# Final residual add moved from a Pool elementwise instruction to an accumulating DMA into the `t_pm` ring, with the store, the buffers and the semaphores around it reworked

A Trainium2 kernel in raw Bass, reviewed for correctness before it was run.

## The reference

~~~python
import numpy as np
import jax
import jax.numpy as jnp
def _softmax(x, axis=-1):
    return jax.nn.softmax(x, axis=axis)
def _gelu(x):
    return jax.nn.gelu(x, approximate=True)
def _silu(x):
    return jax.nn.silu(x)
def _sigmoid(x):
    return jax.nn.sigmoid(x)
def _layernorm(x, axis=-1, eps=1e-5):
    m = jnp.mean(x, axis=axis, keepdims=True)
    v = jnp.var(x, axis=axis, keepdims=True)
    return (x - m) / jnp.sqrt(v + eps)
def _scatter_add(tgt, idx, src, axis=0):
    return tgt.at[idx].add(src)
def _segment_sum(src, seg, n):
    return jax.ops.segment_sum(src, seg, n)
kernel_name = 'mk_metaformer_d1_conv_nchw96_209364'
def setup_inputs(seed: int = 0):
    np.random.seed(seed)
    _w = jnp.asarray
    def _rec_inputs():
        import jax
        import jax.numpy as jnp
        _gk = jax.random.key(seed)
        x = -0.0003483 + 1 * jax.random.normal(jax.random.fold_in(_gk, 1), (16, 96, 96, 96), jnp.float32)
        return x
    x = _rec_inputs()
    def _L0_conv_setup():
        import jax, jax.numpy as jnp
        import numpy as np
        K = 3
        def _unfold(x, k):
            n, c, H, W = x.shape
            Lh, Lw = (H // k, W // k)
            p = x.reshape(n, c, Lh, k, Lw, k)
            p = p.transpose(0, 2, 4, 1, 3, 5)
            return p.reshape(n, Lh * Lw, c, k, k)
        def _fold(p, n, Lh, Lw, ch, k):
            p = p.reshape(n, Lh, Lw, ch, k, k)
            p = p.transpose(0, 3, 1, 4, 2, 5)
            return p.reshape(n, ch, Lh * k, Lw * k)
        def _forward(x, w_mask, w_i1, b_i1, w_i2, b_i2, w_l1, b_l1, w_l2, b_l2, w_conv):
            n, c, H, W = x.shape
            k = K
            Lh, Lw = (H // k, W // k)
            L = Lh * Lw
            NL = n * L
            patches = _unfold(x, k).reshape(NL, c, k, k)
            x_norm = jnp.sqrt((patches ** 2).sum(axis=1))
            w_norm = jnp.sqrt((w_mask ** 2).sum(axis=1))
            y = jnp.einsum('ncij,vc->nvij', patches, w_mask)
            y = y / (x_norm[:, None] * w_norm[None, :, None, None])
            flat = y.reshape(NL, -1)
            idx = jnp.argmax(flat, axis=1)
            max_sim = jnp.take_along_axis(flat, idx[:, None], axis=1)
            max_ch = idx // (k * k)
            max_col = idx % (k * k)
            sim_map_max = jnp.take_along_axis(y, jnp.broadcast_to(max_ch[:, None, None, None], (NL, 1, k, k)), axis=1).reshape(NL, k * k)
            x_flat = patches.reshape(NL, c, k * k)
            max_act = jnp.take_along_axis(x_flat, jnp.broadcast_to(max_col[:, None, None], (NL, c, 1)), axis=2)[:, :, 0]
            vc_vec = w_mask[max_ch]
            integrate = max_act * max_sim + vc_vec * (1.0 - max_sim)
            inp = jnp.concatenate([integrate, sim_map_max], axis=1)
            h = jax.nn.leaky_relu(inp @ w_i1.T + b_i1, 0.2)
            vcs = jnp.tanh(h @ w_i2.T + b_i2)
            h1 = jax.nn.relu(vcs @ w_l1.T + b_l1)
            h2 = h1 @ w_l2.T + b_l2
            h2 = h2.reshape(NL, c // k, k, k)
            out_p = jnp.einsum('ncij,oc->noij', h2, w_conv)
            return _fold(out_p, n, Lh, Lw, c, k)
        key = jax.random.key(seed)
        ks = jax.random.split(key, 12)
        n, ch, res, k, vc = (16, 96, 96, 3, 512)
        c_in = ch // k
        l1_out = c_in * k * k
        s = 0.05
        return {'x': jax.random.normal(ks[0], (n, ch, res, res), jnp.float32), 'w_mask': jax.random.normal(ks[1], (vc, ch), jnp.float32) * s, 'w_i1': jax.random.normal(ks[2], (ch * 3, ch + k * k), jnp.float32) * s, 'b_i1': jnp.zeros((ch * 3,), jnp.float32), 'w_i2': jax.random.normal(ks[3], (ch, ch * 3), jnp.float32) * s, 'b_i2': jnp.zeros((ch,), jnp.float32), 'w_l1': jax.random.normal(ks[4], (l1_out // 2, ch), jnp.float32) * s, 'b_l1': jnp.zeros((l1_out // 2,), jnp.float32), 'w_l2': jax.random.normal(ks[5], (l1_out, l1_out // 2), jnp.float32) * s, 'b_l2': jnp.zeros((l1_out,), jnp.float32), 'w_conv': jax.random.normal(ks[6], (ch, c_in), jnp.float32) * s}
    _L0_conv_all = _L0_conv_setup()
    _L0_conv_in = {k: v for k, v in _L0_conv_all.items() if k in ('w_mask', 'w_i1', 'b_i1', 'w_i2', 'b_i2', 'w_l1', 'b_l1', 'w_l2', 'b_l2', 'w_conv', )}
    del _L0_conv_all
    def _L0_ffn_setup():
        import jax, jax.numpy as jnp
        import numpy as np
        def _float_quantize(x, exp_bits, man_bits):
            bias = 2 ** (exp_bits - 1) - 1
            _, e = jnp.frexp(x)
            e = e - 1
            e = jnp.maximum(e, 1 - bias)
            scale = jnp.exp2((e - man_bits).astype(x.dtype))
            q = jnp.round(x / scale) * scale
            max_val = jnp.asarray((2.0 - 2.0 ** (-man_bits)) * 2.0 ** bias, x.dtype)
            q = jnp.where(jnp.abs(q) > max_val, jnp.sign(q) * jnp.inf, q)
            return jnp.where(x == 0, jnp.zeros_like(x), q)
        EXP_MUL, MAN_MUL = (5, 2)
        EXP_ACC, MAN_ACC = (5, 10)
        q_mul = lambda x: _float_quantize(x, EXP_MUL, MAN_MUL)
        q_acc = lambda x: _float_quantize(x, EXP_ACC, MAN_ACC)
        def _qlinear(x, W, b):
            y = q_acc(jnp.einsum('bsk,nk->bsn', q_mul(x), q_mul(W)))
            return q_acc(y + q_mul(b))
        key = jax.random.key(seed)
        ks = jax.random.split(key, 5)
        n_embd, hidden = (96, 4 * 96)
        B, S = (16, 4096)
        s_in = 1.0 / np.sqrt(n_embd)
        s_h = 1.0 / np.sqrt(hidden)
        return {'x': jax.random.normal(ks[0], (B, S, n_embd), jnp.float32), 'W1': jax.random.normal(ks[1], (hidden, n_embd), jnp.float32) * s_in, 'b1': jax.random.normal(ks[2], (hidden,), jnp.float32) * s_in, 'W2': jax.random.normal(ks[3], (n_embd, hidden), jnp.float32) * s_h, 'b2': jax.random.normal(ks[4], (n_embd,), jnp.float32) * s_h}
    _L0_ffn_all = _L0_ffn_setup()
    _L0_ffn_in = {k: v for k, v in _L0_ffn_all.items() if k in ('W1', 'b1', 'W2', 'b2', )}
    del _L0_ffn_all
    return {
        "x": x,
        "L0_conv_w_mask": _L0_conv_in["w_mask"],
        "L0_conv_w_i1": _L0_conv_in["w_i1"],
        "L0_conv_b_i1": _L0_conv_in["b_i1"],
        "L0_conv_w_i2": _L0_conv_in["w_i2"],
        "L0_conv_b_i2": _L0_conv_in["b_i2"],
        "L0_conv_w_l1": _L0_conv_in["w_l1"],
        "L0_conv_b_l1": _L0_conv_in["b_l1"],
        "L0_conv_w_l2": _L0_conv_in["w_l2"],
        "L0_conv_b_l2": _L0_conv_in["b_l2"],
        "L0_conv_w_conv": _L0_conv_in["w_conv"],
        "L0_ffn_W1": _L0_ffn_in["W1"],
        "L0_ffn_b1": _L0_ffn_in["b1"],
        "L0_ffn_W2": _L0_ffn_in["W2"],
        "L0_ffn_b2": _L0_ffn_in["b2"],
    }
def reference(x, L0_conv_w_mask, L0_conv_w_i1, L0_conv_b_i1, L0_conv_w_i2, L0_conv_b_i2, L0_conv_w_l1, L0_conv_b_l1, L0_conv_w_l2, L0_conv_b_l2, L0_conv_w_conv, L0_ffn_W1, L0_ffn_b1, L0_ffn_W2, L0_ffn_b2):
    import jax
    import jax.numpy as jnp
    def _L0_conv_ref(x, w_mask, w_i1, b_i1, w_i2, b_i2, w_l1, b_l1, w_l2, b_l2, w_conv):
        import jax, jax.numpy as jnp
        import numpy as np
        K = 3
        def _unfold(x, k):
            n, c, H, W = x.shape
            Lh, Lw = (H // k, W // k)
            p = x.reshape(n, c, Lh, k, Lw, k)
            p = p.transpose(0, 2, 4, 1, 3, 5)
            return p.reshape(n, Lh * Lw, c, k, k)
        def _fold(p, n, Lh, Lw, ch, k):
            p = p.reshape(n, Lh, Lw, ch, k, k)
            p = p.transpose(0, 3, 1, 4, 2, 5)
            return p.reshape(n, ch, Lh * k, Lw * k)
        def _forward(x, w_mask, w_i1, b_i1, w_i2, b_i2, w_l1, b_l1, w_l2, b_l2, w_conv):
            n, c, H, W = x.shape
            k = K
            Lh, Lw = (H // k, W // k)
            L = Lh * Lw
            NL = n * L
            patches = _unfold(x, k).reshape(NL, c, k, k)
            x_norm = jnp.sqrt((patches ** 2).sum(axis=1))
            w_norm = jnp.sqrt((w_mask ** 2).sum(axis=1))
            y = jnp.einsum('ncij,vc->nvij', patches, w_mask)
            y = y / (x_norm[:, None] * w_norm[None, :, None, None])
            flat = y.reshape(NL, -1)
            idx = jnp.argmax(flat, axis=1)
            max_sim = jnp.take_along_axis(flat, idx[:, None], axis=1)
            max_ch = idx // (k * k)
            max_col = idx % (k * k)
            sim_map_max = jnp.take_along_axis(y, jnp.broadcast_to(max_ch[:, None, None, None], (NL, 1, k, k)), axis=1).reshape(NL, k * k)
            x_flat = patches.reshape(NL, c, k * k)
            max_act = jnp.take_along_axis(x_flat, jnp.broadcast_to(max_col[:, None, None], (NL, c, 1)), axis=2)[:, :, 0]
            vc_vec = w_mask[max_ch]
            integrate = max_act * max_sim + vc_vec * (1.0 - max_sim)
            inp = jnp.concatenate([integrate, sim_map_max], axis=1)
            h = jax.nn.leaky_relu(inp @ w_i1.T + b_i1, 0.2)
            vcs = jnp.tanh(h @ w_i2.T + b_i2)
            h1 = jax.nn.relu(vcs @ w_l1.T + b_l1)
            h2 = h1 @ w_l2.T + b_l2
            h2 = h2.reshape(NL, c // k, k, k)
            out_p = jnp.einsum('ncij,oc->noij', h2, w_conv)
            return _fold(out_p, n, Lh, Lw, c, k)
        return _forward(x, w_mask, w_i1, b_i1, w_i2, b_i2, w_l1, b_l1, w_l2, b_l2, w_conv)
    def _L0_ffn_ref(x, W1, b1, W2, b2):
        import jax, jax.numpy as jnp
        import numpy as np
        def _float_quantize(x, exp_bits, man_bits):
            bias = 2 ** (exp_bits - 1) - 1
            _, e = jnp.frexp(x)
            e = e - 1
            e = jnp.maximum(e, 1 - bias)
            scale = jnp.exp2((e - man_bits).astype(x.dtype))
            q = jnp.round(x / scale) * scale
            max_val = jnp.asarray((2.0 - 2.0 ** (-man_bits)) * 2.0 ** bias, x.dtype)
            q = jnp.where(jnp.abs(q) > max_val, jnp.sign(q) * jnp.inf, q)
            return jnp.where(x == 0, jnp.zeros_like(x), q)
        EXP_MUL, MAN_MUL = (5, 2)
        EXP_ACC, MAN_ACC = (5, 10)
        q_mul = lambda x: _float_quantize(x, EXP_MUL, MAN_MUL)
        q_acc = lambda x: _float_quantize(x, EXP_ACC, MAN_ACC)
        def _qlinear(x, W, b):
            y = q_acc(jnp.einsum('bsk,nk->bsn', q_mul(x), q_mul(W)))
            return q_acc(y + q_mul(b))
        h = jax.nn.relu(_qlinear(x, W1, b1))
        y = _qlinear(h, W2, b2)
        return y
    def _gn(v, G=32, eps=1e-5):
        B_, C_, H_, W_ = v.shape
        g = v.reshape(B_, G, C_ // G, H_, W_)
        m = jnp.mean(g, axis=(2, 3, 4), keepdims=True)
        s = jnp.var(g, axis=(2, 3, 4), keepdims=True)
        return ((g - m) / jnp.sqrt(s + eps)).reshape(v.shape)
    def _ln_c(v, eps=1e-6):
        m = jnp.mean(v, axis=1, keepdims=True)
        s = jnp.var(v, axis=1, keepdims=True)
        return (v - m) / jnp.sqrt(s + eps)
    def _ln_t(v, eps=1e-5):
        m = jnp.mean(v, axis=-1, keepdims=True)
        s = jnp.var(v, axis=-1, keepdims=True)
        return (v - m) / jnp.sqrt(s + eps)
    def _to_tokens(v):
        B_, C_, H_, W_ = v.shape
        return v.reshape(B_, C_, H_ * W_).transpose(0, 2, 1)
    def _from_tokens(t, like):
        B_, C_, H_, W_ = like.shape
        return t.transpose(0, 2, 1).reshape(B_, C_, H_, W_)
    x = x + _L0_conv_ref(_ln_c(x), L0_conv_w_mask, L0_conv_w_i1, L0_conv_b_i1, L0_conv_w_i2, L0_conv_b_i2, L0_conv_w_l1, L0_conv_b_l1, L0_conv_w_l2, L0_conv_b_l2, L0_conv_w_conv)
    t = _to_tokens(x)
    t = t + _L0_ffn_ref(_ln_t(t), L0_ffn_W1, L0_ffn_b1, L0_ffn_W2, L0_ffn_b2)
    x = _from_tokens(t, x)
    return x
_drawn_inputs = setup_inputs
def setup_inputs(seed=0):
    import zlib
    import numpy as np
    out = dict(_drawn_inputs(seed))
    spreads = {'L0_conv_b_i1': (0.0, 0.33),
     'L0_conv_b_i2': (0.0, 0.268),
     'L0_conv_b_l1': (0.0, 0.1),
     'L0_conv_b_l2': (0.0, 0.1)}
    factors = {}
    for name, (base, spread) in spreads.items():
        noise = np.random.default_rng([zlib.crc32(name.encode()), seed]).standard_normal(out[name].shape)
        drawn = base * np.exp(spread * noise) if base else spread * noise
        out[name] = jnp.asarray(drawn.astype(out[name].dtype))
    for name, factor in factors.items():
        out[name] = (out[name] * factor).astype(out[name].dtype)
    return out
~~~

## The kernel before

This version passed the check below.

Parts that the change does not touch are left out, as marked.

~~~python
from contextlib import ExitStack
import concourse.bass as bass
from concourse import mybir
ALU = mybir.AluOpType
ACT = mybir.ActivationFunctionType
AX_X = mybir.AxisListType.X
F32 = mybir.dt.float32
F32R = mybir.dt.float32r
F16 = mybir.dt.float16
F8 = mybir.dt.float8e5
I32 = mybir.dt.int32
U32 = mybir.dt.uint32
P = 128
C = 96
J = 9
V = 512
NH = 3
H1 = 144
HA = 112
HB = H1 - HA
CC = 32
HID = 384
JC = J * C
JP = J * P
JM = JC + J + 1
HALF = [(0, 5), (5, 9)]
GROUPS = [(0, 2), (2, 4), (4, 6), (6, 8), (8, 9)]
NG = len(GROUPS)
NC = 9
TOK = JP // 3
QUARTIC = (-0.6773455142974854, 0.9603146314620972, -3.18097186088562, 2.961082935333252)
LOAD, SPLIT, MATCH, SELECT, PICK, MIX, INPUT, HIDDEN, CONV, NORM, FFN, FFN2, STORE = range(13)
RING = 8
def build(nc, x_cm, x_pm, w_mask, w_i1t, b_i1, w_i2t, b_i2, w_l1t, b_l1, w_l2, b_l2, w_convt,
          w_1t, b_1, w_2t, b_2, out):
    NT = x_cm.shape[0]
    SLOTS = NT + STORE
    x_rows = x_pm.rearrange("t p (j c) -> (t p j) c", c=C)
    with ExitStack() as ctx:
        def sb(name, shape, dt=F32):
            return ctx.enter_context(nc.sbuf_tensor(name, shape, dt))
        def sem(name):
            return ctx.enter_context(nc.semaphore(name))
        proto_rows = nc.dram_tensor("proto_rows", [V, 2 * C], F32, kind="Internal").ap()
        y_ps = [ctx.enter_context(nc.psum_tensor(f"y_ps{b}", [P, 2, 512], F32)) for b in range(2)]
        bank = [ctx.enter_context(nc.psum_tensor(f"bank{b}", [P, 512], F32)) for b in range(4)]
# ... lines 47 to 77 left out
        f2_q = sb("f2_q", [P, NH, C], F8)
        f2_w = sb("f2_w", [P, NH, C], F16)
        f2_bf = sb("f2_bf", [P, C])
        f2_bq = sb("f2_bq", [P, C], F8)
        f2_b = sb("f2_b", [P, J, C], F16)
        wst = sb("wst", [P, 4, 6])
        wmv = sb("wmv", [P, 4, 2])
        wss = sb("wss", [P, 4])
        wrs = sb("wrs", [P, 4])
        wtmp = sb("wtmp", [P, 4])
        wtmp2 = sb("wtmp2", [P, 4])
        xc = [sb(f"xc{b}", [C, JP]) for b in range(2)]
        xh = [sb(f"xh{b}", [C, JP], F32R) for b in range(2)]
        xl = [sb(f"xl{b}", [C, JP], F32R) for b in range(2)]
        xp = [sb(f"xp{b}", [P, JC]) for b in range(RING)]
        best_y = [sb(f"best_y{b}", [P, J]) for b in range(2)]
        stats = [sb(f"stats{b}", [P, J, 6]) for b in range(2)]
        m_dif = sb("m_dif", [P, J])
        m_sq = sb("m_sq", [P, J])
        x_sums = [sb(f"x_sums{b}", [P, J, 2]) for b in range(RING)]
        mean_t = [sb(f"mean_t{b}", [P, J]) for b in range(2)]
        sq_junk = sb("sq_junk", [P, JC])
        va = [sb(f"va{b}", [P, 4 * J]) for b in range(2)]
        ra = [sb(f"ra{b}", [P, 4 * J]) for b in range(RING)]
        eps = sb("eps", [P, 2 * J])
        r_t = sb("r_t", [P, 4 * J])
        r_u = sb("r_u", [P, 4 * J])
        r_v = sb("r_v", [P, 4 * J])
        r1 = sb("r1", [P, 4 * J])
        cosj = sb("cosj", [P, J])
        top = [sb(f"top{b}", [P, 8]) for b in range(4)]
        top_j = sb("top_j", [P, 8], U32)
        one_j = sb("one_j", [P, J])
        junk_mean = sb("junk_mean", [P, J])
        junk_rstd = sb("junk_rstd", [P, J])
        x_index = [sb(f"x_index{b}", [P, 1], U32) for b in range(2)]
        sel_mean = [sb(f"sel_mean{b}", [P, 1]) for b in range(2)]
        sel_rstd = [sb(f"sel_rstd{b}", [P, 1]) for b in range(2)]
        xsel = [sb(f"xsel{b}", [P, C]) for b in range(2)]
        xn = [sb(f"xn{b}", [P, C]) for b in range(4)]
        xnt = sb("xnt", [C, P])
        top_v = sb("top_v", [P, 8])
        w_index = [sb(f"w_index{b}", [P, 8], U32) for b in range(2)]
        wsel = [sb(f"wsel{b}", [P, 2 * C]) for b in range(2)]
        prod = sb("prod", [P, JC])
        t_dev = [sb(f"t_dev{b}", [P, JC]) for b in range(2)]
        simraw = sb("simraw", [P, J])
        rest = [sb(f"rest{b}", [P, 1]) for b in range(2)]
        wterm = sb("wterm", [P, C])
        mix_in = [sb(f"mix_in{b}", [P, C + J + 1]) for b in range(2)]
        mix_t = sb("mix_t", [C + J + 1, P])
        hid = sb("hid", [C, NH * P])
        vcs = sb("vcs", [C + 1, P])
        h1f = sb("h1f", [HA + 1, 2, P])
        h1h = sb("h1h", [HA + 1, 2, P], F32R)
        h1l = sb("h1l", [HA + 1, P], F32R)
        t_pm = [sb(f"t_pm{b}", [P, JC]) for b in range(RING)]
        tq = [sb(f"tq{b}", [P, JC], F16) for b in range(2)]
        tqt = [sb(f"tqt{b}", [C, JP], F16) for b in range(2)]
        y16 = sb("y16", [P, NH, 3, TOK + 8], F16)
        h16 = sb("h16", [P, NH, J, P + 8], F16)
        h8 = [sb(f"h8{b}", [P, NH, JP], F8) for b in range(2)]
        z16 = sb("z16", [P, JC], F16)
        zb = sb("zb", [P, JC], F16)
        o_pm = [sb(f"o_pm{b}", [P, JC]) for b in range(2)]
        s_mask = sem("prototypes_loaded")
        s_setup = sem("setup_loaded")
        s_pool0 = sem("pool_constants")
        s_dve0 = sem("dve_constants")
        s_comb = sem("comb_copied")
        s_apart = sem("waits_apart")
        s_pe0 = sem("pe_constants")
        s_tab = sem("proto_rows_stored")
        s_xc = [sem(f"xc_loaded{b}") for b in range(2)]
        s_xp = [sem(f"xp_loaded{b}") for b in range(RING)]
        s_xh = sem("xh_ready")
        s_xl = sem("xl_ready")
        s_y = sem("y_filled")
        s_yd = sem("y_drained")
        s_dve = sem("dve_step")
        s_xi = sem("x_index_ready")
        s_xg = [sem(f"xsel_gathered{b}") for b in range(2)]
        s_xn = sem("xn_ready")
        s_xnf = sem("xnt_filled")
        s_xnt = sem("xnt_ready")
        s_ys = sem("ysel_filled")
        s_wi = sem("w_index_ready")
        s_wg = [sem(f"wsel_gathered{b}") for b in range(2)]
        s_pr = sem("prod_ready")
        s_prd = sem("prod_used")
        s_mi = sem("mix_in_ready")
        s_mf = sem("mix_t_filled")
        s_mt = sem("mix_t_ready")
        s_i1 = sem("i1_filled")
        s_hid = sem("hid_ready")
        s_i2 = sem("i2_filled")
        s_vcs = sem("vcs_ready")
        s_l1 = sem("l1_filled")
        s_h1h = sem("h1h_ready")
        s_h1l = sem("h1l_ready")
        s_h1s = sem("h1h_low_part_ready")
        s_cv = sem("conv_filled")
        s_t = sem("t_ready")
        s_mean = sem("mean_t_ready")
        s_sq = sem("sq_t_ready")
        s_rest = sem("rest_ready")
        s_wt = sem("wterm_ready")
        s_rt = sem("root_ready")
        s_dev = sem("t_dev_ready")
        s_tq = sem("tq_ready")
        s_tf = sem("tqt_filled")
        s_tt = sem("tqt_ready")
        s_f1 = sem("ffn1_filled")
        s_y16 = sem("y16_ready")
        s_h16 = sem("h16_ready")
        s_h8 = sem("h8_ready")
        s_f2 = sem("ffn2_filled")
        s_z = sem("z16_ready")
        s_zb = sem("zb_ready")
        s_o = sem("out_ready")
        s_os = [sem(f"out_stored{b}") for b in range(2)]
        block = ctx.enter_context(nc.Block())
        class Run:
            def __init__(self, eng):
                self.eng = eng
            def live(self, s, stage):
                return 0 <= s - stage < NT
            def wait(self, sem, value):
                if value > 0:
                    self.eng.wait_ge(sem, value)
            def landed(self, sems, t):
                n = len(sems)
                self.wait(sems[t % n], 16 * (t // n + 1))
            def apart(self):
                self.eng.sem_inc(s_apart, 1)
            def slots(self, body):
                for s in range(SLOTS):
                    body(s)
        class Steps:
            def __init__(self, run, n):
                self.run, self.n, self.kept = run, n, {}
            def done(self, name, ins):
                ins.then_inc(s_dve, 1)
                self.n += 1
                self.kept[name] = self.n
            def need(self, name):
                self.run.wait(s_dve, self.kept[name])
        N_SETUP = 22
        POOL_A = 5
        POOL0 = 14
        N_DVE0 = 13
        @block.sync
        def _(sp):
            sp.dma_start(proto[:, :, 0:C], w_mask.rearrange("(p q) c -> p q c", q=4)).then_inc(s_mask, 16)
            for dst, src in [
                (i1_w[0:C + J, :], w_i1t), (i1_w[C + J:C + J + 1, :], b_i1),
                (i2_w[:], w_i2t.rearrange("(q k) n -> k q n", q=NH)), (i2_b[:], b_i2),
            ]:
                sp.dma_start(dst, src).then_inc(s_setup, 16)
            sp.wait_ge(s_pool0, 2)
            sp.dma_start(l1_w[0:C, 0, 0:HA], w_l1t[:, 0:HA]).then_inc(s_setup, 16)
            sp.dma_start(l1_w[C:C + 1, 0, 0:HA], b_l1[:, 0:HA]).then_inc(s_setup, 16)
            for i in range(3):
                sp.dma_start(l1_w[0:C, 1, HB * i:HB * (i + 1)], w_l1t[:, HA:]).then_inc(s_setup, 16)
                sp.dma_start(l1_w[C:C + 1, 1, HB * i:HB * (i + 1)], b_l1[:, HA:]).then_inc(s_setup, 16)
            sp.wait_ge(s_dve0, 1)
            sp.dma_start(proto_rows.rearrange("(p q) c -> p q c", q=4), proto[:]).then_inc(s_tab, 16)
            run = Run(sp)
            def slot(s):
                if run.live(s, LOAD):
                    t = s
                    run.wait(s_xh, t - 1)
                    run.wait(s_xl, t - 1)
                    sp.dma_start(xc[t % 2][:], x_cm[t]).then_inc(s_xc[t % 2], 16)
                if run.live(s, SPLIT):
                    t = s - SPLIT
                    run.wait(s_t, 2 * (t - RING + 1))
                    sp.dma_start(xp[t % RING][:], x_pm[t]).then_inc(s_xp[t % RING], 16)
                if run.live(s, STORE):
                    t = s - STORE
                    run.wait(s_o, t + 1)
                    sp.dma_start(out[t], o_pm[t % 2][:]).then_inc(s_os[t % 2], 16)
            run.slots(slot)
            for b in range(2):
                sp.wait_ge(s_os[b], 16 * (NT // 2))
            sp.wait_ge(s_tab, 16)
        @block.gpsimd
        def _(pool):
            done = [0]
            def step(ins):
                ins.then_inc(s_pool0, 1)
                done[0] += 1
                pool.wait_ge(s_pool0, done[0])
            step(pool.memset(l1_w[:], 0.0))
            step(pool.memset(l1_w[C:C + 1, 0, HA:], 1.0))
            step(pool.memset(ident[:], 0.0))
            step(pool.affine_select(out=ident[:], in_=ident[:], compare_op=ALU.not_equal, fill=1.0, base=0,
                                    pattern=[[-1, P]], channel_multiplier=1))
            step(pool.memset(comb[:], 0.0))
            assert done[0] == POOL_A
            step(pool.iota(iota_i[:, 0:J], pattern=[[1, J]], base=0, channel_multiplier=0))
            step(pool.iota(iota_i[:, J:], pattern=[[JP, NT]], base=0, channel_multiplier=J))
            for b in range(2):
                step(pool.memset(mix_in[b][:, C + J:], 1.0))
                step(pool.memset(tq[b][:], 0.0))
            for b in range(2):
                step(pool.memset(va[b][:], 1.0))
            step(pool.memset(vcs[C:C + 1, :], 1.0))
            assert done[0] == POOL0
            pool.wait_ge(s_tab, 16)
            run = Run(pool)
            def gather_x(s):
                if run.live(s, SELECT):
                    t = s - SELECT
                    run.wait(s_xi, t + 1)
                    run.wait(s_xn, t - 1)
                    run.apart()
                    pool.indirect_dma_start(
                        out=xsel[t % 2][:], out_offset=None, in_=x_rows,
                        in_offset=bass.IndirectOffsetOnAxis(ap=x_index[t % 2][:, 0:1], axis=0)).then_inc(s_xg[t % 2], 16)
            def lock(s):
                if run.live(s, MATCH) or run.live(s, NORM):
                    run.wait(s_rt, s - MATCH + 1)
            def t_norm(s):
                if run.live(s, NORM):
                    t = s - NORM
                    run.wait(s_dev, t + 1)
                    run.wait(s_tf, 2 * (t - 1))
                    run.apart()
                    pool.tensor_tensor(
                        tq[t % 2][:].bitcast(F8).rearrange("p (j c b) -> p j c b", j=J, b=2)[:, :, :, 1],
                        t_dev[t % 2][:].rearrange("p (j c) -> p j c", c=C),
                        ra[(s - MATCH) % RING][:, 3 * J:4 * J].unsqueeze(2).to_broadcast([P, J, C]), ALU.mult,
                        saturate=False).then_inc(s_tq, 1)
            def t_center(s):
                if run.live(s, CONV):
                    t = s - CONV
                    run.wait(s_mean, t + 1)
                    run.wait(s_t, 2 * (t + 1))
                    run.wait(s_tq, t - 1)
                    pool.tensor_tensor(
                        t_dev[t % 2][:].rearrange("p (j c) -> p j c", c=C),
                        t_pm[t % RING][:].rearrange("p (j c) -> p j c", c=C),
                        mean_t[t % 2][:].unsqueeze(2).to_broadcast([P, J, C]), ALU.subtract).then_inc(s_dev, 1)
            def product(s):
                if run.live(s, MIX):
                    t = s - MIX
                    run.landed(s_wg, t)
                    run.wait(s_prd, t)
                    pool.tensor_tensor(
                        prod[:].rearrange("p (j c) -> p j c", c=C),
                        xp[t % RING][:].rearrange("p (j c) -> p j c", c=C),
                        wsel[t % 2][:, C:2 * C].unsqueeze(1).to_broadcast([P, J, C]),
                        ALU.mult).then_inc(s_pr, 1)
            def output(s):
                if run.live(s, STORE):
                    t = s - STORE
                    run.wait(s_zb, t + 1)
                    run.wait(s_t, 2 * (t + 1))
                    run.landed(s_os, t - 2)
                    pool.tensor_tensor(o_pm[t % 2][:], t_pm[t % RING][:], zb[:], ALU.add).then_inc(s_o, 1)
            def low_x(s):
                if run.live(s, SPLIT):
                    t = s - SPLIT
                    run.landed(s_xc, t)
                    run.wait(s_xh, t + 1)
                    run.wait(s_y, NG * (t - 1))
                    pool.tensor_tensor(xl[t % 2][:], xc[t % 2][:], xh[t % 2][:].bitcast(F32),
                                       ALU.subtract).then_inc(s_xl, 1)
            def low_h(s):
                if run.live(s, HIDDEN):
                    t = s - HIDDEN
                    run.wait(s_h1h, t + 1)
                    run.wait(s_cv, 2 * t)
                    pool.tensor_tensor(h1l[:], h1f[:, 0, :], h1h[:, 0, :].bitcast(F32), ALU.subtract).then_inc(s_h1l, 1)
            def gather_w(s):
                if run.live(s, PICK):
                    t = s - PICK
                    run.wait(s_wi, t + 1)
                    run.wait(s_mi, t - 1)
                    run.wait(s_pr, t - 1)
                    run.apart()
                    pool.indirect_dma_start(
                        out=wsel[t % 2][:], out_offset=None, in_=proto_rows,
                        in_offset=bass.IndirectOffsetOnAxis(ap=w_index[t % 2][:, 0:1], axis=0)).then_inc(s_wg[t % 2], 16)
            def slot(s):
                lock(s)
                t_norm(s)
                gather_x(s)
                t_center(s)
                product(s)
                output(s)
                low_x(s)
                low_h(s)
                gather_w(s)
            run.slots(slot)
        @block.scalar
        def _(act):
            run = Run(act)
            for dst, src in [
                (l2_w[:, :, 0:HA], w_l2.rearrange("(c j) k -> c j k", j=J)[:, :, 0:HA]),
                *[(l2_w[:, :, HA + 1 + HB * i:HA + 1 + HB * (i + 1)],
                   w_l2.rearrange("(c j) k -> c j k", j=J)[:, :, HA:]) for i in range(3)],
                (l2_b[:], b_l2), (conv_w[:], w_convt),
                (f1_f[:], w_1t), (f1_bf[:], b_1), (f2_f[:], w_2t.rearrange("(q k) n -> k q n", q=NH)),
                (f2_bf[:], b_2.to_broadcast([P, C])),
            ]:
                act.dma_start(dst, src).then_inc(s_setup, 16)
            for n in range(4):
                k, (j0, j1) = n // 2, HALF[n % 2]
                rows = HA + 1 if k == 0 else 3 * HB
                act.wait_ge(s_pe0, 5 + n)
                act.wait_ge(s_pool0, POOL_A)
                act.copy(comb[0:rows, k, j0 * C:j1 * C], bank[n][0:rows, 0:(j1 - j0) * C]).then_inc(s_comb, 1)
            def ffn1_out(s, k):
                if run.live(s, FFN):
                    t = s - FFN
                    q, r = k // 3, k % 3
                    run.wait(s_f1, NC * t + k + 1)
                    run.wait(s_h16, NH * (t - 1) + q + 1)
                    act.copy(y16[:, q, r, 0:TOK], bank[0][:, 0:TOK]).then_inc(s_y16, 1)
            def hidden8(s, stage, q):
                if run.live(s, stage):
                    t = s - stage
                    run.wait(s_h16, NH * t + q + 1)
                    run.wait(s_f2, 2 * (t - 1))
                    run.apart()
                    act.activation(h8[t % 2][:, q, :].rearrange("p (j l) -> p j l", l=P), h16[:, q, :, 0:P], ACT.Copy,
                                   saturate=False).then_inc(s_h8, 1)
# ... lines 407 to 420 left out
            def squares(s, js):
                if run.live(s, CONV):
                    t = s - CONV
                    for j in js:
                        if j == 0:
                            run.wait(s_dev, t + 1)
                            run.wait(s_rt, s - MATCH)
                            run.apart()
                        ins = act.activation(sq_junk[:, j * C:(j + 1) * C], t_dev[t % 2][:, j * C:(j + 1) * C],
                                             ACT.Square, accum_out=va[(s + 1) % 2][:, J + j:J + j + 1])
# ... lines 431 to 450 left out
            def high(s):
                if run.live(s, SPLIT):
                    t = s - SPLIT
                    run.landed(s_xc, t)
                    run.wait(s_y, NG * (t - 1))
                    act.copy(xh[t % 2][:], xc[t % 2][:]).then_inc(s_xh, 1)
# ... lines 457 to 466 left out
            def weighted(s):
                if run.live(s, MIX):
                    t = s - MIX
                    run.landed(s_wg, t)
                    run.wait(s_rest, t + 1)
                    run.wait(s_mi, t)
# ... lines 473 to 509 left out
        def _(pe):
# ... lines 511 to 576 left out
            def ffn2(s, n):
                if run.live(s, FFN2):
# ... lines 579 to 581 left out
                    run.wait(s_h8, NH * (t + 1))
                    run.apart()
                    for j in range(j0, j1):
                        for q in range(NH):
# ... lines 586 to 682 left out
        def _(dve):
            run = Run(dve)
            def rsqrt_seed(va, ra, u):
                yield dve.tensor_scalar(u.bitcast(I32), va.bitcast(I32), 1, None, ALU.logical_shift_right)
                yield dve.tensor_scalar(ra.bitcast(I32), u.bitcast(I32), -1.0, float(0x5F3759DF),
                                        ALU.mult, ALU.add)
            def newton(va, ra, u, w):
                yield dve.tensor_tensor(u, ra, ra, ALU.mult)
                yield dve.scalar_tensor_tensor(w, u, -0.5, va, ALU.mult, ALU.mult)
                yield dve.scalar_tensor_tensor(ra, w, 1.5, ra, ALU.add, ALU.mult)
            once = [0]
            def step(ins):
# ... lines 695 to 701 left out
            step(dve.tensor_tensor(wtmp[:], wmv[:, :, 0], wmv[:, :, 0], ALU.mult))
            step(dve.tensor_tensor(wtmp2[:], wtmp[:], wmv[:, :, 1], ALU.add))
            step(dve.tensor_scalar(wss[:], wtmp2[:], float(C), None, ALU.mult))
            for ins in rsqrt_seed(wss[:], wrs[:], wtmp[:]):
# ... lines 706 to 738 left out
            dve.wait_ge(s_comb, 4)
            step(dve.tensor_reduce(comb_sum[:], comb[:, :, 0:JC].rearrange("k h (j c) -> k h j c", c=C), AX_X, ALU.add))
            step(dve.tensor_scalar(comb[:, :, JC:JC + J], comb_sum[:], 1.0 / C, None, ALU.mult))
            step(dve.tensor_copy(comb_hi[:], comb[:]))
            dve.tensor_tensor(comb_lo[:], comb[:, 0, :], comb_hi[:, 0, :].bitcast(F32), ALU.subtract)
# ... lines 744 to 754 left out
            def cos(s):
                if run.live(s, SELECT):
                    t = s - SELECT
                    run.wait(s_rt, t + 1)
                    run.wait(s_yd, NG * (t + 1))
                    steps.done("top", dve.tensor_tensor_reduce(cosj[:], best_y[t % 2][:], ra[t % RING][:, 0:J], 1.0, -3e38,
                                                               ALU.mult, ALU.max, top[t % 4][:, 0:1]))
            def best_j(s):
                if run.live(s, SELECT):
                    t = s - SELECT
                    steps.need("top")
                    run.apart()
                    steps.done("top_j", dve.max_index(top_j[:], top[t % 4][:], cosj[:]))
            def index(s):
                if run.live(s, SELECT):
                    t = s - SELECT
                    steps.need("top_j")
                    dve.tensor_tensor(x_index[t % 2][:], top_j[:, 0:1], row_base[:, t:t + 1], ALU.add).then_inc(s_xi, 1)
            def one_hot(s):
                if run.live(s, SELECT):
                    steps.need("top_j")
                    steps.done("one", dve.tensor_scalar(one_j[:], iota_j[:], top_j[:, 0:1], None, ALU.is_equal))
            def pick_mean(s):
                if run.live(s, SELECT):
                    t = s - SELECT
                    steps.need("one")
                    dve.tensor_tensor_reduce(junk_mean[:], one_j[:], x_sums[t % RING][:, :, 0], 0.5, 0.0, ALU.mult, ALU.add,
                                             sel_mean[t % 2][:])
            def pick_root(s):
                if run.live(s, SELECT):
                    t = s - SELECT
                    steps.done("sel", dve.tensor_tensor_reduce(
                        junk_rstd[:], one_j[:], ra[t % RING][:, 2 * J:3 * J], 1.0, 0.0, ALU.mult, ALU.add, sel_rstd[t % 2][:]))
            def low_part(s):
                if run.live(s, CONV):
                    run.wait(s_h1h, s - CONV + 1)
                    dve.tensor_tensor(h1h[0:HB, 1, :], h1f[0:HB, 1, :], h1h[0:HB, 1, :].bitcast(F32),
                                      ALU.subtract).then_inc(s_h1s, 1)
            def x_dif(s):
                if run.live(s, MATCH):
                    st = stats[(s - MATCH) % 2]
                    steps.need("x")
                    steps.done("dif", dve.tensor_tensor(m_dif[:], st[:, :, 1], st[:, :, 4], ALU.subtract))
            def x_sum(s):
                if run.live(s, MATCH):
                    t = s - MATCH
                    st = stats[t % 2]
                    steps.done("sum", dve.tensor_tensor(x_sums[t % RING][:], st[:, :, 1:3], st[:, :, 4:6], ALU.add))
            def x_sq(s):
                if run.live(s, MATCH):
                    steps.need("dif")
                    steps.done("sq", dve.scalar_tensor_tensor(m_sq[:], m_dif[:], C / 4.0, m_dif[:], ALU.mult, ALU.mult))
            def x_norm(s):
                if run.live(s, MATCH):
                    t = s - MATCH
                    steps.need("sq")
                    steps.done("norm", dve.tensor_tensor(va[s % 2][:, 0:J], x_sums[t % RING][:, :, 1], m_sq[:], ALU.add))
            def variances(s):
                if run.live(s, MATCH) or run.live(s, NORM):
                    if run.live(s, MATCH):
                        steps.need("norm")
                    if run.live(s, NORM):
                        run.wait(s_sq, s - NORM + 1)
                        run.apart()
                    steps.done("va", dve.scalar_tensor_tensor(va[s % 2][:, 2 * J:], va[s % 2][:, 0:2 * J], 1.0 / C, eps[:],
                                                              ALU.mult, ALU.add))
            def mix_sims(s):
                if run.live(s, INPUT):
                    t = s - INPUT
                    steps.need("sim")
                    dve.tensor_tensor(mix_in[t % 2][:, C:C + J], simraw[:], ra[t % RING][:, 0:J],
                                      ALU.mult).then_inc(s_prd, 1)
            def mix_row(s):
                if run.live(s, INPUT):
                    t = s - INPUT
                    run.wait(s_wt, t + 1)
                    dve.scalar_tensor_tensor(mix_in[t % 2][:, 0:C], xn[t % 4][:], top[t % 4][:, 0:1], wterm[:],
                                             ALU.mult, ALU.add).then_inc(s_mi, 1)
            def remainder(s):
                if run.live(s, MIX):
                    t = s - MIX
                    dve.tensor_scalar(rest[t % 2][:], top[t % 4][:, 0:1], -1.0, 1.0, ALU.mult, ALU.add).then_inc(s_rest, 1)
            def normed_x(s):
                if run.live(s, PICK):
                    t = s - PICK
                    run.landed(s_xg, t)
                    steps.need("sel")
                    dve.tensor_scalar(xn[t % 4][:], xsel[t % 2][:], sel_mean[t % 2][:, 0:1], sel_rstd[t % 2][:, 0:1],
                                      ALU.subtract, ALU.mult).then_inc(s_xn, 1)
            def ffn2_bias(s):
                if run.live(s, STORE):
                    t = s - STORE
                    run.wait(s_z, 2 * (t + 1))
                    run.wait(s_o, t)
                    dve.tensor_tensor(zb[:], z16[:], f2_b[:].rearrange("p j c -> p (j c)"), ALU.add).then_inc(s_zb, 1)
            def root(s, k):
                if run.live(s, MATCH) or run.live(s, NORM):
                    v, r = va[s % 2], ra[(s - MATCH) % RING]
                    if k == 0:
                        steps.need("va")
                        steps.done("guess", dve.tensor_scalar(r_t[:].bitcast(I32), v[:].bitcast(I32), -0.5, float(0x5F1A56BF),
                                                              ALU.mult, ALU.add))
                    if k == 1:
                        steps.need("guess")
                        steps.done("square", dve.tensor_tensor(r_u[:], r_t[:], r_t[:], ALU.mult))
                    if k == 2:
                        steps.need("square")
                        steps.done("w", dve.tensor_tensor(r_v[:], r_u[:], v[:], ALU.mult))
                    if k == 3:
                        steps.need("w")
                        steps.done("first", dve.scalar_tensor_tensor(r_u[:], r_v[:], QUARTIC[0], r_v[:], ALU.add, ALU.mult))
                    if k == 4:
                        steps.done("second", dve.scalar_tensor_tensor(r1[:], r_v[:], QUARTIC[2], r_v[:], ALU.add, ALU.mult))
                    if k == 5:
                        steps.need("first")
                        steps.done("part", dve.scalar_tensor_tensor(r_t[:], r_u[:], QUARTIC[1], r_t[:], ALU.add, ALU.mult))
                    if k == 6:
                        steps.need("part")
                        dve.scalar_tensor_tensor(r[:], r1[:], QUARTIC[3], r_t[:], ALU.add, ALU.mult).then_inc(s_rt, 1)
            def y_max(s, g):
                if run.live(s, MATCH):
                    t = s - MATCH
                    n = NG * t + g
                    j0, j1 = GROUPS[g]
                    run.wait(s_y, n + 1)
                    dve.tensor_reduce(best_y[t % 2][:, j0:j1], y_ps[n % 2][:, 0:j1 - j0, :], AX_X,
                                      ALU.max).then_inc(s_yd, 1)
            def x_stats(s, js):
                if run.live(s, SPLIT):
                    t = s - SPLIT
                    for j in js:
                        if j == 0:
                            run.landed(s_xp, t)
                        ins = dve.bn_stats(stats[t % 2][:, j, :], xp[t % RING][:, j * C:(j + 1) * C])
                    if js[-1] == J - 1:
                        steps.done("x", ins)
            def ffn_bias(s, stage, q):
                if run.live(s, stage):
                    t = s - stage
                    run.wait(s_y16, NC * t + 3 * (q + 1))
                    dve.tensor_scalar(h16[:, q, :, 0:P], y16[:, q, :, 0:TOK], f1_b[:, q:q + 1], 0.0, ALU.add,
                                      ALU.max).then_inc(s_h16, 1)
            def residual(s, n):
                if run.live(s, CONV):
                    t = s - CONV
                    j0, j1 = HALF[n]
                    run.wait(s_cv, 2 * t + n + 1)
                    dve.tensor_tensor(t_pm[t % RING][:, j0 * C:j1 * C], bank[2 + n][:, 0:(j1 - j0) * C],
                                      xp[t % RING][:, j0 * C:j1 * C], ALU.add).then_inc(s_t, 1)
            def t_mean(s):
                if run.live(s, CONV):
                    t = s - CONV
                    dve.scalar_tensor_tensor(mean_t[t % 2][:], x_sums[t % RING][:, :, 0], 0.5,
                                             bank[3][:, JC - HALF[1][0] * C:JC - HALF[1][0] * C + J],
                                             ALU.mult, ALU.add).then_inc(s_mean, 1)
            def best_v(s):
                if run.live(s, PICK):
                    run.wait(s_ys, s - PICK + 1)
                    run.apart()
                    steps.done("top_v", dve.max(top_v[:], bank[3][:]))
            def v_index(s):
                if run.live(s, PICK):
                    t = s - PICK
                    steps.need("top_v")
                    run.apart()
                    dve.max_index(w_index[t % 2][:], top_v[:], bank[3][:]).then_inc(s_wi, 1)
            def sims(s):
                if run.live(s, MIX):
                    run.wait(s_pr, s - MIX + 1)
                    steps.done("sim", dve.tensor_reduce(
                        simraw[:], prod[:].rearrange("p (j c) -> p j c", c=C), AX_X, ALU.add))
            def slot(s):
                cos(s)
                low_part(s)
                x_dif(s)
                x_sum(s)
                best_j(s)
                x_sq(s)
                index(s)
                x_norm(s)
                ffn2_bias(s)
                mix_sims(s)
                one_hot(s)
                variances(s)
                mix_row(s)
                normed_x(s)
                root(s, 0)
                pick_mean(s)
                root(s, 1)
                pick_root(s)
                root(s, 2)
                root(s, 3)
                remainder(s)
                root(s, 4)
                root(s, 5)
                root(s, 6)
                residual(s, 0)
                y_max(s, 0)
                residual(s, 1)
                t_mean(s)
                ffn_bias(s, FFN2, 2)
                y_max(s, 1)
                x_stats(s, [0, 1, 2])
                ffn_bias(s, FFN, 0)
                y_max(s, 2)
                ffn_bias(s, FFN, 1)
                best_v(s)
                x_stats(s, [3, 4])
                x_stats(s, [5])
                v_index(s)
                x_stats(s, [6, 7, 8])
                y_max(s, 3)
# ... lines 967 to 969 left out
def kernel(x, L0_conv_w_mask, L0_conv_w_i1, L0_conv_b_i1, L0_conv_w_i2, L0_conv_b_i2, L0_conv_w_l1,
# ... lines 971 to 978 left out
    arrays = {
        "x_cm": v.transpose(0, 2, 1, 4, 6, 3, 5).reshape(-1, C, JP),
        "x_pm": v.transpose(0, 2, 3, 5, 4, 6, 1).reshape(-1, P, JC),
        "w_mask": L0_conv_w_mask,
        "w_i1t": np.asarray(L0_conv_w_i1).T, "b_i1": np.asarray(L0_conv_b_i1).reshape(1, -1),
# ... lines 984 to 992 left out
    args = [nc.dram_tensor(k, a.shape, mybir.dt.from_np(a.dtype), kind="ExternalInput").ap()
            for k, a in arrays.items()]
    nt = arrays["x_pm"].shape[0]
    args.append(nc.dram_tensor("out", (nt, P, JC), F32, kind="ExternalOutput").ap())
# ... lines 997 to 1001 left out
~~~

## The change

The last step of each tile adds the FFN result `zb` to the residual `t_pm`. The change hands that add to a GpSimd-issued DMA with `accum_op=ALU.add`, which widens `zb` from fp16 and adds it in place, so Pool no longer runs a two-input elementwise pass. The store then reads `t_pm[t % RING]` directly and the two `o_pm` buffers go away. New waits keep the accumulate behind the centring read, keep `zb` until the DMA has read it, and keep a ring slot until its store has landed.

~~~diff
--- before.py
+++ after.py
@@ -138,9 +138,8 @@
         h16 = sb("h16", [P, NH, J, P + 8], F16)
         h8 = [sb(f"h8{b}", [P, NH, JP], F8) for b in range(2)]
         z16 = sb("z16", [P, JC], F16)
         zb = sb("zb", [P, JC], F16)
-        o_pm = [sb(f"o_pm{b}", [P, JC]) for b in range(2)]
         s_mask = sem("prototypes_loaded")
         s_setup = sem("setup_loaded")
         s_pool0 = sem("pool_constants")
         s_dve0 = sem("dve_constants")
@@ -193,9 +192,9 @@
         s_h8 = sem("h8_ready")
         s_f2 = sem("ffn2_filled")
         s_z = sem("z16_ready")
         s_zb = sem("zb_ready")
-        s_o = sem("out_ready")
+        s_o = [sem(f"t_pm_out{b}") for b in range(2)]
         s_os = [sem(f"out_stored{b}") for b in range(2)]
         block = ctx.enter_context(nc.Block())
         class Run:
             def __init__(self, eng):
@@ -254,10 +253,10 @@
                     run.wait(s_t, 2 * (t - RING + 1))
                     sp.dma_start(xp[t % RING][:], x_pm[t]).then_inc(s_xp[t % RING], 16)
                 if run.live(s, STORE):
                     t = s - STORE
-                    run.wait(s_o, t + 1)
-                    sp.dma_start(out[t], o_pm[t % 2][:]).then_inc(s_os[t % 2], 16)
+                    run.landed(s_o, t)
+                    sp.dma_start(out[t], t_pm[t % RING][:]).then_inc(s_os[t % 2], 16)
             run.slots(slot)
             for b in range(2):
                 sp.wait_ge(s_os[b], 16 * (NT // 2))
             sp.wait_ge(s_tab, 16)
@@ -333,10 +332,11 @@
                 if run.live(s, STORE):
                     t = s - STORE
                     run.wait(s_zb, t + 1)
                     run.wait(s_t, 2 * (t + 1))
-                    run.landed(s_os, t - 2)
-                    pool.tensor_tensor(o_pm[t % 2][:], t_pm[t % RING][:], zb[:], ALU.add).then_inc(s_o, 1)
+                    run.wait(s_dev, t + 1)
+                    run.apart()
+                    pool.dma_start(t_pm[t % RING][:], zb[:], accum_op=ALU.add).then_inc(s_o[t % 2], 16)
             def low_x(s):
                 if run.live(s, SPLIT):
                     t = s - SPLIT
                     run.landed(s_xc, t)
@@ -844,9 +844,9 @@
             def ffn2_bias(s):
                 if run.live(s, STORE):
                     t = s - STORE
                     run.wait(s_z, 2 * (t + 1))
-                    run.wait(s_o, t)
+                    run.landed(s_o, t - 1)
                     dve.tensor_tensor(zb[:], z16[:], f2_b[:].rearrange("p j c -> p (j c)"), ALU.add).then_inc(s_zb, 1)
             def root(s, k):
                 if run.live(s, MATCH) or run.live(s, NORM):
                     v, r = va[s % 2], ra[(s - MATCH) % RING]
@@ -898,8 +898,10 @@
                 if run.live(s, CONV):
                     t = s - CONV
                     j0, j1 = HALF[n]
                     run.wait(s_cv, 2 * t + n + 1)
+                    if n == 0:
+                        run.landed(s_os, t - RING)
                     dve.tensor_tensor(t_pm[t % RING][:, j0 * C:j1 * C], bank[2 + n][:, 0:(j1 - j0) * C],
                                       xp[t % RING][:, j0 * C:j1 * C], ALU.add).then_inc(s_t, 1)
             def t_mean(s):
                 if run.live(s, CONV):
~~~

## The check

The check is the build for the chip, then a run in the instruction-level simulator with its race detector on. The run must end, and the outputs must be finite and agree with the reference within bounds. The ways it can end:

A. it passes
B. a data race: two accesses to the same memory (SBUF, PSUM or DRAM) that nothing orders, a PSUM bank conflict among them
C. a semaphore race: a wait that different increments can meet, or an increment or clear that is not ordered with a wait and can change what the wait sees
D. deadlock or hang: instructions wait on each other for ever, whether the build finds the cycle, the simulator stops, or the run times out
E. NaN or inf turns up in an output or on the way
F. wrong values: finite, but they differ from the reference by more than the check allows
G. a read of memory that was never written or still holds another tile's data, or an access out of bounds
H. the build refuses the kernel: no space, an operand or instruction that the hardware rules do not allow, or a check of the builder such as low-precision accumulation
I. the chip stops the program with an error

## The review, before the run

**`t_pm` before the accumulate.** `residual` writes both halves on DVE and Pool waits `run.wait(s_t, 2 * (t + 1))`. In the code shown, the only other reader is `t_center`, which signals `s_dev`; the new `run.wait(s_dev, t + 1)` covers it. Safe.

**`zb`.** DVE writes it and Pool waits `s_zb >= t + 1`. DVE rewrites it only after `run.landed(s_o, t - 1)`. At t = 0 the value is 16 * (-1 // 2 + 1) = 0, so there is no wait. Safe.

**`s_o[t % 2]`.** Accumulate t+1 needs `zb` of t+1, which needs accumulate t landed. Accumulates are therefore fully serialised, and each semaphore has one DMA in flight. The SP wait `run.landed(s_o, t)` is unambiguous.

**`t_pm` reuse.** `residual` for tile t waits `run.landed(s_os, t - RING)` at n == 0; n == 1 follows on the same engine. For t < 8 the value is at most 0. For t = 8 it is `s_os[0] >= 16`. The threshold and parity are right if only one store per semaphore is outstanding.

**`s_os[t % 2]`, the doubtful place.** The old `output` had `run.landed(s_os, t - 2)` before writing `o_pm`. Store t therefore could not be issued until store t-2 had landed. That line is gone, and SP now waits only for `s_o` before a store.

The remaining chain, for store t+2 in slot t+14:
- Pool's `output` follows `t_center` of tile t+6 in the same slot.
- That `t_center` waits for `residual` of tile t+6, which waits for store t-2.
- So store t-2 is known to have landed. This chain does not say the same of store t.
- The wait for store t comes only at `residual` of tile t+8, in DVE slot t+16.
- Store t+4 is held behind that wait through `t_center` of t+8, but store t+2 is not.

With numbers: `residual` of tile 8 waits `s_os[0] >= 16`, meaning store 0. Store 2 may already be issued, and it also adds 16 to `s_os[0]`. If both were in flight, eight increments from each store would meet the wait while half of store 0 is still reading `t_pm[0]`.

The Trainium skill's DMA page says this directly: two DMAs in flight on one semaphore can satisfy a wait before the earlier one has fully landed, and one queue does not give FIFO completion. The rest of the kernel avoids the case. `xp` has one semaphore per ring slot, and `s_xc`, `s_xg` and `s_wg` each allow one DMA in flight. Here the reuse distance became eight while the semaphores stayed at two. Four semaphores, or an SP wait for store t-2, would close it.

In simulated time store 0 is probably long finished by slot 16, so the values should be right. The race detector should object to a wait that two unordered DMAs can meet. If it treats one queue as completing in order, the version passes.

**Deadlock.** Store t-8 belongs to slot t+4 and the wait for it to DVE slot t+8, so it needs nothing from the waiting slot. `s_dev` for a storing tile was raised four slots earlier. The end waits of 16 * (NT // 2), with NT = 128, equal the total of 64 stores per semaphore. No cycle found.

**Build rules.** Accumulate and cast are both SWDGE-only per the Trainium skill's DMA page, and this DMA is issued from GpSimd. Shapes match at [128, 864], and each run is below the 2048-element CCE limit. The combination of fp16 source, fp32 destination and accumulate is the one legality question left. Removing `o_pm` frees SBUF, and the change adds one semaphore.

**Numerics.** The fp16 `zb` widens exactly, so an fp32 add gives what the Pool add gave. No uninitialised read appears, because `residual` fills `t_pm` first.

Least trust: `s_os`, shared by two stores that may be in flight together.

A 0.22, B 0.07, C 0.60, D 0.02, E 0.01, F 0.02, G 0.01, H 0.04, I 0.01

Forecast: C

## The result

The version failed with a semaphore race.

~~~text
SemaphoreRace: DVE (I-45995) waits for semaphore $166 out_stored0 >= 944, which can be met by SP (I-929) (incremented it to 944) and also by SP (I-933) (incremented it to 960): on hardware the wait may pass after either.
~~~

## The repair

A later version passed the same check. Against the failing version:

~~~diff
--- before.py
+++ after.py
@@ -188,19 +188,19 @@
         s_tt = sem("tqt_ready")
         s_f1 = sem("ffn1_filled")
         s_y16 = sem("y16_ready")
         s_h16 = sem("h16_ready")
         s_h8 = sem("h8_ready")
         s_f2 = sem("ffn2_filled")
         s_z = sem("z16_ready")
         s_zb = sem("zb_ready")
         s_o = [sem(f"t_pm_out{b}") for b in range(2)]
-        s_os = [sem(f"out_stored{b}") for b in range(2)]
+        s_os = [sem(f"out_stored{b}") for b in range(RING)]
         block = ctx.enter_context(nc.Block())
         class Run:
             def __init__(self, eng):
                 self.eng = eng
             def live(self, s, stage):
                 return 0 <= s - stage < NT
             def wait(self, sem, value):
                 if value > 0:
                     self.eng.wait_ge(sem, value)
@@ -249,22 +249,22 @@
                     run.wait(s_xl, t - 1)
                     sp.dma_start(xc[t % 2][:], x_cm[t]).then_inc(s_xc[t % 2], 16)
                 if run.live(s, SPLIT):
                     t = s - SPLIT
                     run.wait(s_t, 2 * (t - RING + 1))
                     sp.dma_start(xp[t % RING][:], x_pm[t]).then_inc(s_xp[t % RING], 16)
                 if run.live(s, STORE):
                     t = s - STORE
                     run.landed(s_o, t)
-                    sp.dma_start(out[t], t_pm[t % RING][:]).then_inc(s_os[t % 2], 16)
+                    sp.dma_start(out[t], t_pm[t % RING][:]).then_inc(s_os[t % RING], 16)
             run.slots(slot)
-            for b in range(2):
-                sp.wait_ge(s_os[b], 16 * (NT // 2))
+            for b in range(RING):
+                sp.wait_ge(s_os[b], 16 * (NT // RING))
             sp.wait_ge(s_tab, 16)
         @block.gpsimd
         def _(pool):
             done = [0]
             def step(ins):
                 ins.then_inc(s_pool0, 1)
                 done[0] += 1
                 pool.wait_ge(s_pool0, done[0])
             step(pool.memset(l1_w[:], 0.0))
~~~

## Which parts matter

Each of these was run through the same check:

- only the part of the repair at lines 197 to 197 (from `s_os = [sem(f"out_stored{b}") for b in range(2)]`) of the failing version: deadlocked ("DeadlockException: Deadlock detected! / simulate(): machine quiescent with 17 timeline(s) still parked — deadlock: /   core 0 I-1437: parked on SemWait { wait: SyncWait { sync_type: semaphore, id: 148, ant_name: Some("mean_t_ready"), wait_mode: sem_ge_imm, wait_value: Some(11), wait_reg: None }, receive_overhead_ns: 8 }")
- only the part of the repair at lines 258 to 261 (from `sp.dma_start(out[t], t_pm[t % RING][:]).then_inc(s_os[t % 2], 16)`) of the failing version: was refused by the build ("IndexError: list index out of range /   line 228, in build: @block.sync /   line 259, in _: run.slots(slot)")

## Why

**The lines.** The store now signals `then_inc(s_os[t % 2], 16)` from `t_pm[t % RING]`, and `residual` waits `run.landed(s_os, t - RING)`. The change also removed `run.landed(s_os, t - 2)` from Pool's `output`. That line had kept store t from being issued before store t-2 landed, so each of the two semaphores had one store in flight.

**The arithmetic.** NT is 128, from 16·96·96·96 / (128·864). With two semaphores `landed` waits for 16·(t // 2 + 1). The value 944 is 16·59, so the awaited store is tile 116 and the waiter is `residual` of tile 124, in DVE slot 132. Store 116 is issued in slot 128. Store 118, in slot 130, brings the same semaphore to 960. Nothing makes store 118 wait for store 116, so increments from either can meet the wait. This is the tool's sentence.

**Why so late.** The same pattern exists from tile 8 on, yet the tool names 944. One explanation fits the counts.
- While loads run, SP issues an `xp` load in slot t+13, after store t in slot t+12.
- DVE's `x_stats` waits for that load in slot t+13. `ffn2_bias` for store t+2 follows on DVE in slot t+14.
- If the detector takes a wait on a later DMA of SP as proof that the earlier ones have landed, store t+2 is thereby issued after store t has landed. It cannot also order the increments of two stores in flight, or the reported pair would be no race.
- The last `xp` load, of tile 127, is issued in slot 128, before store 116. Store 116 is the first with no load behind it.

The detector's rule is not printed, so this remains an inference. Whether 944 is the first race or only the one reported is not settled either.

**The repair.** `s_os = [sem(f"out_stored{b}") for b in range(RING)]` and `s_os[t % RING]` give each ring slot its own semaphore. Store t+8 is the next on that semaphore. It waits for accumulate t+8, which waits `run.wait(s_t, 2 * (t + 1))` for its own tile. That `residual` has already waited for store t. So one store is in flight per semaphore, at the tail too. This cures the fault; it does not just silence the check. The final waits become 16·(128 // 8) = 256, matching sixteen stores each.

**The parts.** Neither works alone.
- With only the longer list, stores still signal `s_os[0]` and `s_os[1]`. In DVE slot 18, `residual(s, 0)` of tile 10 comes before `t_mean` of tile 10, and it waits for `s_os[2] >= 16`, which nothing raises. Pool's `t_center` of tile 10 then waits for `mean_t_ready` to reach 11, as printed.
- With only the indexing, `s_os[t % RING]` leaves the two-entry list at t = 2, hence the `IndexError`.

The accumulating DMA, `s_o`, the `zb` wait and the `s_dev` wait stay untouched in the repair. They are not the cause.

## On a chip

Harm is possible: the wait could pass on a mix of increments, and DVE would overwrite `t_pm` while the older store still reads it, so part of that output tile would be wrong. The Trainium skill's page "DMA: Bandwidth & Descriptors" reports such early passes on trn2 when two DMAs in flight share a semaphore, and says completion is not FIFO per issuing engine. Nothing shown says how often it would happen here, and the store is issued four slots before the wait.

## The review in hindsight

The review was right, and the deciding step was tracing what the removed `run.landed(s_os, t - 2)` had guaranteed. It then found that the remaining chain proves only store t-2 landed when store t+2 is issued, and set the reuse distance of eight against two semaphores.

One step was left open: "If it treats one queue as completing in order, the version passes." The review did not trace what order such a rule would give. After slot 128 SP issues no more loads, so any order the detector may draw through a later load is missing from store 116 on. The reported value, 944, is exactly that store. Counting the last trips, where LOAD and SPLIT are no longer live, would have shown that, if the order comes through later loads, the tail has less of it than the middle. The worked example with tile 8 names the same pair of lines but not the pair the tool reported.

The suggested four semaphores also hold by count for every store that `residual` waits for (t up to 119): store t+4 sits behind `t_center` of tile t+8, and so behind the wait for store t. From t = 120 on there is no tile t+8, so stores t and t+4 may be in flight together, but only the final waits, for the full count, ask for them. That variant was not run.

## What to carry to other kernels

When a change deletes a buffer, list what its reuse wait also ordered; here it kept one store in flight per semaphore. When a ring grows deeper, match the number of DMA semaphores to the DMAs that can be in flight, and show that each semaphore's next DMA is issued only after the previous one has landed. Count the drain trips separately, because stages that have stopped no longer supply ordering. Change the semaphore list and every index into it together: half of that change gave a deadlock or a build error.
